# A change to a kernel

A Trainium2 kernel in Tile for eight cores. Each change is traced through the code before it is run; then its result is given, and at the end why.

## The inputs

From the reference program:

~~~python
kernel_name = 'mk_flamingo_gated_d1_seqx_r4_7c1413'
~~~

The reference program's inputs, by name, type and shape, before any split over the cores:

~~~text
x: bfloat16 [4, 512, 512]
ctx_2048: bfloat16 [4, 512, 512]
mask_Bx1xS2_ff0: bfloat16 [4, 1, 512]
g_xattn: bfloat16 [1]
g_ffn: bfloat16 [1]
L0_ffn_router: bfloat16 [512, 8]
L0_ffn_w_up_gate: bfloat16 [8, 512, 704]
L0_ffn_w_down: bfloat16 [8, 352, 512]
L0_ffn_shared_w_up_gate: bfloat16 [512, 2816]
L0_ffn_shared_w_down: bfloat16 [1408, 512]
~~~

## The kernel

This version passes the check below.

~~~python
import numpy as np
import ml_dtypes
import concourse.bass as bass
from concourse import mybir
from concourse.replica_groups import get_cc_xor_peer_info
BF = mybir.dt.bfloat16
F32 = mybir.dt.float32
ACT = mybir.ActivationFunctionType
OP = mybir.AluOpType
AX = mybir.AxisListType
GROUPS = [list(range(8))]
P = 128
D = 512
NE = 8
HID = 352
JS = 1408
CAP = 640
CT = 52
NCH = -(-P // CT)
PIECES = [(t, h, h + 256) for t in range(2) for h in (0, 256)]
EPS_LN = 1e-5
EPS_Q = 1e-12
FP8_MAX = 448.0
def input_shard_spec():
    return {
        "x": (("core_a", "core_b"), "hbm", None),
        "ctx_2048": (("core_a", "core_b"), None, None),
        "mask_Bx1xS2_ff0": (("core_a", "core_b"), None, None),
    }
def _consts(nc):
    c = np.zeros((P, 128 * 3 + NCH * CT), dtype=np.float32)
    c[:, 0:128] = np.eye(P)
    c[:, 128:256] = np.triu(np.ones((P, P)), 1)
    c[:, 256:384] = 1.0
    c[:, 384:] = np.arange(1, NCH * CT + 1)[None, :]
    cb = nc.inline_tensor(c.astype(ml_dtypes.bfloat16), name="const_bf")
    cf = nc.inline_tensor(np.eye(P, dtype=np.float32), name="const_f32")
    sel = np.zeros((8, 8, 128), dtype=np.float32)
    for p in range(8):
        sel[p, :p, :] = 1.0
    cs = nc.inline_tensor(sel.reshape(64, 128).astype(ml_dtypes.bfloat16), name="const_sel")
    return cb, cf, cs
def kernel(tc, ins, outs):
    nc = tc.nc
    V, S, G, T, Y = nc.vector, nc.scalar, nc.gpsimd, nc.tensor, nc.sync
    x_d = ins["x"].rearrange("b (t p) d -> p (b t) d", p=P)
    ctx_d = ins["ctx_2048"].rearrange("b (k p) d -> p (b k) d", p=P)
    bias_d = ins["mask_Bx1xS2_ff0"].rearrange("b o d -> (b o) d")
    router_d = ins["L0_ffn_router"].rearrange("(k p) e -> p k e", p=P)
    wug_d, wd_d = ins["L0_ffn_w_up_gate"], ins["L0_ffn_w_down"]
    swug_d, swd_d = ins["L0_ffn_shared_w_up_gate"], ins["L0_ffn_shared_w_down"]
    out_d = outs[0].rearrange("b s d -> (b s) d")
    cb_d, cf_d, cs_d = _consts(nc)
    def sync_dep(a, b):
        tc.add_manual_dep(
            a.ins, b.ins.name,
            mybir.DependencyInfo(mybir.DependencyClass.Sync, mybir.DependencyReason.DATA),
            reason="keep the DMA queue clear for the exchange")
    EP, EA, EV, EG = mybir.EngineType.PE, mybir.EngineType.Activation, mybir.EngineType.DVE, mybir.EngineType.Pool
    with tc.sbuf_pool(name="wts", bufs=1) as wp, tc.sbuf_pool(name="sb", bufs=1) as sb, \
            tc.sbuf_pool(name="rot", bufs=4) as rot, \
            tc.psum_pool(name="acc", bufs=1) as pacc, tc.psum_pool(name="mm", bufs=6) as pmm:
        def mm(name):
            return pmm.tile([P, 512], F32, name=name, tag="mm")
        def tl(name, shape, dt=F32, tag=None):
            return sb.tile(shape, dt, name=name, tag=tag or name)
        mxx, mxc, cnt = tl("mxx", [P, 1]), tl("mxc", [P, 1]), tl("cnt", [1, NE], BF)
        axx, axc, cnta = tl("axx", [P, 8, 1]), tl("axc", [P, 8, 1]), tl("cnta", [8, NE], BF)
        yo = tl("yo", [P, 2, D], BF)
        every = tl("every", [P, 7, 2, D], BF)
        with tc.collective(replica_groups=GROUPS, shared_outs=[axx[:], axc[:], cnta[:], every[:]], sems=3 + len(PIECES)) as cc, \
                tc.manual_schedule(engines={EP, EA, EV, EG}):
            sems = list(cc.sems)
            gx = tl("gx", [P, 2], BF)
            S.dma_start(out=gx[:, 0:1], in_=ins["g_xattn"][:].partition_broadcast(P))
            S.dma_start(out=gx[:, 1:2], in_=ins["g_ffn"][:].partition_broadcast(P))
            x = tl("x", [P, 2, D], BF)
            for t in range(2):
                Y.dma_start(out=x[:, t, :], in_=x_d[:, t, :])
            ca = tl("ca", [P, 2, 4, D], BF, "B")
            ctx, aC = ca[:, 0], ca[:, 1]
            for h in range(2):
                Y.dma_start(out=ctx[:, 2 * h:2 * h + 2, :], in_=ctx_d[:, 2 * h:2 * h + 2, :])
            idf = tl("idf", [P, P])
            Y.dma_start(out=idf[:], in_=cf_d[:])
            bias = tl("bias", [P, D], BF)
            Y.dma_start(out=bias[:], in_=bias_d.flatten().partition_broadcast(P))
            cb = tl("cb", [P, 384 + NCH * CT], BF)
            Y.dma_start(out=cb[:], in_=cb_d[:])
            idb, tri, ones, iota1 = cb[:, 0:128], cb[:, 128:256], cb[:, 256:384], cb[:, 384:384 + CT]
            router = tl("router", [P, 4, NE], BF)
            Y.dma_start(out=router[:], in_=router_d)
            swug = wp.tile([P, 4, 2 * JS], BF, name="swug")
            swd = wp.tile([P, 11, D], BF, name="swd")
            wug = wp.tile([P, 4, NE * 704 + 32], BF, name="wug")
            wd = wp.tile([P, NE, 3, D], BF, name="wd")
            swug_v = swug_d.rearrange("(k p) m -> p k m", p=P)
            V.memset(wug[:, :, NE * 704:], 0.0)
            def load_su(a, b):
                return [Y.dma_start(out=swug[:, :, a:b], in_=swug_v[:, :, a:b])]
            def load_e(e):
                return [
                    Y.dma_start(out=wug[:, :, e * 704:(e + 1) * 704], in_=wug_d[e].rearrange("(k p) m -> p k m", p=P)),
                    Y.dma_start(out=wd[:, e, 0:2, :], in_=wd_d[e, 0:256, :].rearrange("(k p) d -> p k d", p=P)),
                    Y.dma_start(out=wd[0:96, e, 2, :], in_=wd_d[e, 256:352, :]),
                ]
            load_su(0, 704)
            epsb = tl("epsb", [P, 1])
            V.memset(epsb[:], EPS_LN)
            onesf = tl("onesf", [P, P])
            V.memset(onesf[:], 1.0)
            S.preload_act_table(ACT.Sqrt)
            heb = [tl(f"he{i}", [P, 3, 2, 64], BF) for i in range(3)]
            Pw = tl("Pw", [P, 2, 4, 2, 64], BF)
            for h in heb:
                V.memset(h[:], 0.0)
            V.memset(Pw[:], 0.0)
            st, mv, rstd, xn = tl("st", [P, 2, 6]), tl("mv", [P, 2, 2]), tl("rstd", [P, 2]), tl("xn", [P, 2, D], F32, "A")
            pmx, dg = tl("pmx", [P, 2]), tl("dg", [P, 2, P])
            for t in range(2):
                V.bn_stats(st[:, t, :], x[:, t, :])
                V.bn_aggr(mv[:, t, :], st[:, t, :])
                S.activation(rstd[:, t:t + 1], mv[:, t, 1:2], ACT.Sqrt, bias=epsb[:])
            for t in range(2):
                V.reciprocal(rstd[:, t:t + 1], rstd[:, t:t + 1])
                V.tensor_scalar(xn[:, t, :], x[:, t, :], mv[:, t, 0:1], rstd[:, t:t + 1], op0=OP.subtract, op1=OP.mult)
            V.tensor_reduce(out=pmx[:, 0:1], in_=xn[:], axis=AX.XY, op=OP.max, apply_absolute_value=True)
            for h in range(2):
                S.activation(aC[:, 2 * h:2 * h + 2, :], ctx[:, 2 * h:2 * h + 2, :], ACT.Abs)
            def spread_a(w):
                V.tensor_scalar(dg[:, w, :], idf[:], pmx[:, w:w + 1], None, op0=OP.mult)
                p1 = mm(f"p1{w}")
                T.matmul(p1[:, 0:128], onesf[:], dg[:, w, :], start=True, stop=True)
                return p1
            def spread_b(p1, dst, out, sem):
                V.tensor_reduce(out=dst[:], in_=p1[:, 0:128], axis=AX.X, op=OP.max)
                inc = cc.remote_dma_broadcast_einops(out[:], dst[:], remote_sem=sem, repeat="R p f -> S p R f")
                trig = cc.last_trigger
                cc.wait_inc(sem, inc, acquire=[out[:]])
                return trig
            def warm(n):
                w = mm(f"warm{n}")
                for _ in range(n):
                    T.matmul(w[:], idb, aC[:, 0, :], start=True, stop=True)
            xnT = [mm("xnT0"), mm("xnT1")]
            for j in range(4):
                for t in range(2):
                    T.transpose(xnT[j // 2][:, (j % 2) * 256 + t * 128:(j % 2) * 256 + t * 128 + 128],
                                xn[:, t, j * 128:(j + 1) * 128], idf[:])
            aX = tl("aX", [P, 2, D], BF)
            for j in range(2):
                S.activation(aX[:, j, :], xnT[j][:], ACT.Abs)
            tg = tl("tg", [P, 2])
            S.preload_act_table(ACT.Silu)
            S.activation(tg[:], gx[:], ACT.Tanh)
            bg, xb = tl("bg", [P, D]), tl("xb", [P, 2, D])
            S.activation(bg[:], bias[:], ACT.Copy, scale=tg[:, 0:1])
            xq, cq = tl("xq", [P, 4, 256], BF), tl("cq", [P, 4, D], BF, "C")
            mX, mC = tl("mX", [P, 2, D], BF), tl("mC", [P, 4, D], BF)
            nidb = tl("nidb", [P, P], BF)
            p1x = spread_a(0)
            S.preload_act_table(ACT.Sqrt)
            f1, f2 = tl("f1", [P, 2, D], BF), tl("f2", [P, D], BF)
            V.tensor_tensor(f1[:], aC[:, 0:2, :], aC[:, 2:4, :], op=OP.max)
            V.tensor_tensor(f2[:], f1[:, 0, :], f1[:, 1, :], op=OP.max)
            trigx = spread_b(p1x, mxx, axx, sems[0])
            V.tensor_reduce(out=pmx[:, 1:2], in_=f2[:], axis=AX.X, op=OP.max)
            warm(3)
            p1c = spread_a(1)
            warm(5)
            rcs = tl("rcs", [P, NE])
            pr = mm("rcs")
            for k in range(4):
                T.matmul(pr[:, 0:NE], ones, router[:, k, :], start=(k == 0), stop=(k == 3))
            S.activation(rcs[:], pr[:, 0:NE], ACT.Copy)
            sc, sc20, iv, iv20, amx = (tl(n, [P, 2]) for n in ("sc", "sc20", "iv", "iv20", "amx"))
            def scales(w, src):
                o = slice(w, w + 1)
                V.tensor_reduce(out=amx[:, o], in_=src[:].rearrange("p r w -> p w r"), axis=AX.X, op=OP.max)
                V.tensor_scalar(iv20[:, o], amx[:, o], EPS_Q, 2.0 ** -20 / FP8_MAX, op0=OP.max, op1=OP.mult)
                V.tensor_scalar(iv[:, o], amx[:, o], EPS_Q, 1.0 / FP8_MAX, op0=OP.max, op1=OP.mult)
                V.reciprocal(sc20[:, o], iv20[:, o])
                V.reciprocal(sc[:, o], iv[:, o])
            def big(dst, ab, w):
                V.tensor_scalar(dst, ab, sc20[:, w:w + 1], 24576.0, op0=OP.mult, op1=OP.max)
            def shifted(src, m, w, name):
                tt = rot.tile([P, D], F32, name=name, tag="qt")
                V.scalar_tensor_tensor(tt[:], src, sc[:, w:w + 1], m, op0=OP.mult, op1=OP.add)
                return tt
            def back_pe(dst, tt, m, name):
                pq = mm(name)
                T.matmul(pq[:], nidb[:], m, start=True, stop=False)
                T.matmul(pq[:], idf[:], tt[:], start=False, stop=True)
                S.activation(dst, pq[:], ACT.Copy)
            scales(0, axx)
            V.tensor_scalar(nidb[:], idb, -1.0, None, op0=OP.mult)
            big(mX[:], aX[:], 0)
            trig1 = spread_b(p1c, mxc, axc, sems[1])
            for d in load_su(1408, 1792):
                sync_dep(d, trigx)
            loads = load_su(1792, 2112) + load_su(704, 1408) + load_su(2112, 2816)
            for e in range(NE):
                loads += load_e(e)
            loads.append(Y.dma_start(out=swd[:], in_=swd_d.rearrange("(k p) d -> p k d", p=P)))
            for d in loads:
                sync_dep(d, trig1)
            pid = nc.sync.partition_id()
            sel = tl("sel", [8, P], BF)
            Y.dma_start(out=sel[:], in_=cs_d[bass.ds(pid * 8, 8), :])
            G.tensor_tensor(xb[:, 0, :], x[:, 0, :], bg[:], op=OP.add)
            G.tensor_tensor(xb[:, 1, :], x[:, 1, :], bg[:], op=OP.add)
            pa = [pacc.tile([P, D], F32, name=f"xa{t}", tag=f"acc{t}") for t in range(2)]
            v3, t3 = tl("v3", [P, D]), tl("t3", [P, D])
            tx = [shifted(xnT[j][:], mX[:, j, :], 0, f"tx{j}") for j in range(2)]
            scales(1, axc)
            big(mC[:, 2:4, :], aC[:, 2:4, :], 1)
            S.activation(v3[:], ctx[:, 3, :], ACT.Copy, scale=sc[:, 1:2])
            for j in range(2):
                back_pe(xq[:, 2 * j:2 * j + 2, :].rearrange("p a b -> p (a b)"), tx[j], mX[:, j, :], f"qx{j}")
            G.tensor_tensor(t3[:], v3[:], mC[:, 3, :], op=OP.add)
            G.tensor_tensor(cq[:, 3, :], t3[:], mC[:, 3, :], op=OP.subtract)
            big(mC[:, 0:2, :], aC[:, 0:2, :], 1)
            tcs = [shifted(ctx[:, k, :], mC[:, k, :], 1, f"tc{k}") for k in range(3)]
            back_pe(cq[:, 0, :], tcs[0], mC[:, 0, :], "qc0")
            for k in (1, 2):
                V.tensor_tensor(cq[:, k, :], tcs[k][:], mC[:, k, :], op=OP.subtract)
            dq = tl("dq", [P, 1])
            V.scalar_tensor_tensor(dq[:], iv[:, 0:1], iv[:, 1:2], tg[:, 0:1], op0=OP.mult, op1=OP.mult)
            for t, k in [(t, k) for t in range(2) for k in (3, 0, 1, 2)]:
                T.matmul(pa[t][:], xq[:, k, t * 128:(t + 1) * 128], cq[:, k, :], start=(k == 3), stop=(k == 2))
            warm(3)
            x1, x1T = tl("x1", [P, 2, D]), tl("x1T", [P, 2, 2, D], BF, "A")
            st2, mv2, rstd2 = tl("st2", [P, 2, 6]), tl("mv2", [P, 2, 2]), tl("rstd2", [P, 2])
            xhi, xT = tl("xhi", [P, 2, D], BF), tl("xT", [P, 2, 4, 128], BF)
            def resid(t, a, b):
                V.scalar_tensor_tensor(x1[:, t, a:b], pa[t][:, a:b], dq[:], xb[:, t, a:b], op0=OP.mult, op1=OP.add)
            def ln2_s(t):
                V.bn_stats(st2[:, t, :], x1[:, t, :])
                V.bn_aggr(mv2[:, t, :], st2[:, t, :])
                S.activation(rstd2[:, t:t + 1], mv2[:, t, 1:2], ACT.Sqrt, bias=epsb[:])
            def norm(dst, t, a, b):
                V.tensor_scalar(dst[:, t, a:b], x1[:, t, a:b], mv2[:, t, 0:1], rstd2[:, t:t + 1], op0=OP.subtract, op1=OP.mult)
            def tr(src, dst, t, nm, a, b, on_act):
                pt = pmm.tile([P, b - a, 128], BF, name=f"pt{nm}{t}{a}", tag="mm")
                for j in range(a, b):
                    T.transpose(pt[:, j - a, :], src[:, t, j * 128:(j + 1) * 128], idb)
                if on_act:
                    S.activation(dst[:, t, a:b, :], pt[:], ACT.Copy)
                else:
                    V.tensor_copy(dst[:, t, a:b, :], pt[:])
            def tr32(t):
                pt = mm(f"x1T{t}")
                for j in range(4):
                    T.transpose(pt[:, j * 128:(j + 1) * 128], x1[:, t, j * 128:(j + 1) * 128], idf[:])
                S.activation(x1T[:, t, 0, :], pt[:], ACT.Copy)
                return pt
            resid(0, 0, D)
            ln2_s(0)
            resid(1, 0, 256)
            px = [tr32(0)]
            warm(3)
            V.reciprocal(rstd2[:, 0:1], rstd2[:, 0:1])
            norm(xhi, 0, 0, 256)
            norm(xhi, 0, 256, 512)
            tr(xhi, xT, 0, "h", 0, 2, True)
            resid(1, 256, 512)
            tr(xhi, xT, 0, "h", 2, 4, False)
            warm(1)
            ln2_s(1)
            S.preload_act_table(ACT.Silu)
            V.reciprocal(rstd2[:, 1:2], rstd2[:, 1:2])
            norm(xhi, 1, 0, D)
            def tr_low(t):
                V.tensor_tensor(x1T[:, t, 1, :], px[t][:], x1T[:, t, 0, :], op=OP.subtract)
            tr_low(0)
            hs = tl("hs", [P, 11, 256], BF)
            def su(t, m0):
                n = min(2, 11 - m0)
                pu = mm(f"su{t}{m0}")
                for i in range(n):
                    for gu in range(2):
                        o = pu[:, (gu * 2 + i) * 128:(gu * 2 + i) * 128 + 128]
                        c0 = gu * JS + (m0 + i) * 128
                        for k in range(4):
                            T.matmul(o, swug[:, k, c0:c0 + 128], xT[:, t, k, :], start=(k == 0), stop=(k == 3))
                sg = rot.tile([P, 256], BF, name=f"sg{t}{m0}", tag="sg")
                S.activation(sg[:, 0:n * 128], pu[:, 0:n * 128], ACT.Silu)
                V.tensor_tensor(hs[:, m0:m0 + n, t * 128:(t + 1) * 128],
                                sg[:, 0:n * 128].rearrange("p (a b) -> p a b", b=128),
                                pu[:, 256:256 + n * 128].rearrange("p (a b) -> p a b", b=128), op=OP.mult)
            lg, m8, i8f, w2 = tl("lg", [P, 2, NE]), tl("m8", [P, 2, 8]), tl("i8f", [P, 2, 2]), tl("w2", [P, 2, 2])
            i8 = tl("i8", [P, 2, 8], mybir.dt.uint32)
            M, M0, M1 = tl("M", [P, 2, NE], BF), tl("M0", [P, 2, NE]), tl("M1", [P, 2, NE])
            Wc, io8 = tl("Wc", [P, 2, NE]), tl("io8", [P, NE])
            def route_pe(t):
                pl = mm(f"lg{t}")
                for k in range(8):
                    T.matmul(pl[:, 0:NE], x1T[:, t, k // 4, (k % 4) * 128:(k % 4) * 128 + 128], router[:, k % 4, :],
                             start=(k == 0), stop=(k == 7))
                return pl
            def route_top(pl):
                for t in range(2):
                    V.tensor_scalar(M0[:, t, :], rcs[:], mv2[:, t, 0:1], None, op0=OP.mult)
                for t in range(2):
                    V.tensor_tensor(lg[:, t, :], pl[t][:, 0:NE], M0[:, t, :], op=OP.subtract)
                for t in range(2):
                    V.max(m8[:, t, :], lg[:, t, :])
                for t in range(2):
                    V.max_index(i8[:, t, :], m8[:, t, :], lg[:, t, :])
                V.tensor_tensor(w2[:, :, 0], m8[:, :, 0], m8[:, :, 1], op=OP.subtract)
                V.tensor_copy(i8f[:], i8[:, :, 0:2])
                V.tensor_tensor(w2[:, :, 1], w2[:, :, 0], rstd2[:], op=OP.mult)
                for t in range(2):
                    V.tensor_scalar(M0[:, t, :], io8[:], i8f[:, t, 0:1], None, op0=OP.is_equal)
                    V.tensor_scalar(M1[:, t, :], io8[:], i8f[:, t, 1:2], None, op0=OP.is_equal)
                V.tensor_tensor(M[:], M0[:], M1[:], op=OP.add)
                S.activation(w2[:, :, 1], w2[:, :, 1], ACT.Tanh, scale=0.5)
            w3, Mw, lpg, Wv = tl("w3", [P, 2, 2]), tl("Mw", [P, 2, NE]), tl("lpg", [P, 2, NE]), tl("Wv", [P, 2, NE])
            def route_w():
                for i, f in enumerate((0.5, -0.5)):
                    V.tensor_scalar(w3[:, :, i], w2[:, :, 1], f, 0.5, op0=OP.mult, op1=OP.add)
                for t in range(2):
                    V.tensor_scalar(Mw[:, t, :], M0[:, t, :], w3[:, t, 0:1], None, op0=OP.mult)
                for t in range(2):
                    V.scalar_tensor_tensor(Wc[:, t, :], M1[:, t, :], w3[:, t, 1:2], Mw[:, t, :], op0=OP.mult, op1=OP.add)
            def capacity():
                pb = mm("pb")
                T.matmul(pb[:, 0:NE], sel[:], cnta[:], start=True, stop=True)
                T.matmul(pb[:, NE:2 * NE], sel[:], cnta[:], start=True, stop=False)
                T.matmul(pb[:, NE:2 * NE], ones, M[:, 0, :], start=False, stop=True)
                V.tensor_tensor(lpg[:], lp[:], pb[:, 0:2 * NE].rearrange("p (a b) -> p a b", a=2), op=OP.add)
                V.scalar_tensor_tensor(Wv[:], lpg[:], float(CAP), Wc[:], op0=OP.is_lt, op1=OP.mult)
            def slots(dst, iota, t):
                V.tensor_tensor(dst[:, t, :, :], iota.unsqueeze(1).to_broadcast([P, NE, CT]),
                                lm[:, t, :].unsqueeze(2).to_broadcast([P, NE, CT]), op=OP.is_equal)
            V.tensor_scalar(io8[:], iota1[:, 0:NE], -1.0, None, op0=OP.add)
            su(0, 0)
            px.append(tr32(1))
            su(0, 2)
            tr_low(1)
            su(0, 4)
            pl = [route_pe(0), route_pe(1)]
            route_top(pl)
            tr(xhi, xT, 1, "h", 0, 4, False)
            su(0, 6)
            su(0, 8)
            pc = mm("pc")
            for t in range(2):
                T.matmul(pc[0:1, t * NE:(t + 1) * NE], ones[:, 0:1], M[:, t, :], start=True, stop=True)
            cn2, nmx, nmi = tl("cn2", [1, 2, NE]), tl("nmx", [1, 1]), tl("nmi", [1, 1], mybir.dt.int32)
            V.tensor_copy(cn2[:], pc[0:1, 0:2 * NE].rearrange("p (a b) -> p a b", a=2))
            V.tensor_tensor(cnt[:], cn2[:, 0, :], cn2[:, 1, :], op=OP.add)
            inc = cc.remote_dma_broadcast_einops(cnta[:], cnt[:], remote_sem=sems[2], repeat="R p f -> S (R p) f")
            cc.wait_inc(sems[2], inc, acquire=[cnta[:]])
            lp, lm, lmf = tl("lp", [P, 2, NE]), tl("lm", [P, 2, NE], BF), tl("lmf", [P, 2, NE])
            Pm = tl("Pm", [P, 2, NE, CT], BF)
            pp = mm("pp")
            for t in range(2):
                T.matmul(pp[:, t * NE:(t + 1) * NE], tri, M[:, t, :], start=True, stop=True)
            V.tensor_copy(lp[:], pp[:, 0:2 * NE].rearrange("p (a b) -> p a b", a=2))
            V.tensor_reduce(out=nmx[:], in_=cn2[:], axis=AX.XY, op=OP.max)
            V.scalar_tensor_tensor(lm[:], lp[:], 1.0, M[:], op0=OP.add, op1=OP.mult)
            V.tensor_copy(nmi[:], nmx[:])
            V.tensor_copy(lmf[:], lm[:])
            for t in range(2):
                slots(Pm, iota1, t)
                su(0, 10) if t == 0 else su(1, 0)
            most = nc.values_load(nmi[:], min_val=0, max_val=P,
                                  skip_runtime_bounds_check_because="a count of one tile's 128 tokens")
            XeT = tl("XeT", [P, 4, 4, 4, CT], BF)
            oe, Sc = tl("oe", [P, 2, 4, D], BF, "B"), tl("Sc", [P, 2, 4, 128], BF, "C")
            def gather(pm):
                for j in range(4):
                    for t in range(2):
                        pg = mm(f"pg{j}{t}")
                        T.matmul(pg[:, 0:NE * CT], xhi[:, t, j * 128:(j + 1) * 128], pm[:, t, :, :].rearrange("p a b -> p (a b)"),
                                 start=True, stop=True)
                        dst = XeT[:, j, :, 1:3, :] if t else XeT[:, j, :, 0:4:3, :]
                        src = pg[:, 0:NE * CT].rearrange("p (a b c) -> p a b c", a=4, b=2)
                        if t:
                            V.tensor_copy(dst, src)
                        else:
                            S.activation(dst, src, ACT.Copy)
            def up(e):
                pgt, put = mm(f"eg{e}"), mm(f"eu{e}")
                n = 2 * CT
                rhs = [XeT[:, k, e // 2, 2 * (e % 2):2 * (e % 2) + 2, :].rearrange("p a b -> p (a b)") for k in range(4)]
                for gu, pt in ((0, pgt), (1, put)):
                    for m in range(3):
                        c0 = e * 704 + gu * HID + m * 128
                        for k in range(4):
                            T.matmul(pt[:, m * n:(m + 1) * n], wug[:, k, c0:c0 + 128], rhs[k], start=(k == 0), stop=(k == 3))
                sg = rot.tile([P, 3 * n], BF, name=f"esg{e}", tag="esg")
                S.activation(sg[:], pgt[:, 0:3 * n], ACT.Silu)
                he = heb[e % 3]
                V.tensor_tensor(he[:, :, :, 0:CT], sg[:].rearrange("p (a b c) -> p a b c", a=3, b=2),
                                put[:, 0:3 * n].rearrange("p (a b c) -> p a b c", a=3, b=2), op=OP.mult)
            def down(e):
                po = mm(f"po{e}")
                for m in range(3):
                    kp = P if m < 2 else 96
                    T.matmul(po[:], heb[e % 3][0:kp, m, :, :].rearrange("p a b -> p (a b)"), wd[0:kp, e, m, :],
                             start=(m == 0), stop=(m == 2))
                S.activation(oe[0:64, e % 2, e // 2, :], po[0:64, :], ACT.Copy)
                V.tensor_copy(oe[64:128, 1 - e % 2, e // 2, :], po[64:128, :])
            def combine_w(pm, t):
                for q in range(2):
                    V.tensor_tensor(Pw[:, t, :, q ^ t, 0:CT], pm[:, t, q::2, :], Wv[:, t, q::2].unsqueeze(2).to_broadcast([P, 4, CT]), op=OP.mult)
            def combine_t(t):
                pt = pmm.tile([P, 4, 128], BF, name=f"ps{t}", tag="mm")
                for e in range(4):
                    T.transpose(pt[:, e, :], Pw[:, t, e, :, :].rearrange("p a b -> p (a b)"), idb)
                V.tensor_copy(Sc[:, t, :, :], pt[:])
            with tc.If(most > CT):
                route_w()
                capacity()
                io2, pm2 = tl("io2", [P, CT], BF), tl("pm2", [P, 2, CT], BF)
                pw2, sc2 = tl("pw2", [P, 2, 2, 64], BF), tl("sc2", [P, 2, 128], BF)
                xe2, oe2 = tl("xe2", [P, 4, 2, CT], BF), tl("oe2", [P, D], BF)
                V.memset(pw2[:], 0.0)
                he, n = heb[0], 2 * CT
                with tc.For_i(CT, NCH * CT, CT) as c:
                    with tc.For_i(0, NE) as e:
                        V.tensor_copy(io2[:], cb[:, bass.ds(384 + c, CT)])
                        for t in range(2):
                            V.tensor_scalar(pm2[:, t, :], io2[:], lmf[:, t, bass.ds(e, 1)], None, op0=OP.is_equal)
                            V.tensor_scalar(pw2[:, t, t, 0:CT], pm2[:, t, :], Wv[:, t, bass.ds(e, 1)], None, op0=OP.mult)
                        pg, ps = mm(f"xg"), pmm.tile([P, 2, 128], BF, name=f"xs", tag="mm")
                        for j in range(4):
                            for t in range(2):
                                T.matmul(pg[:, j * n + t * CT:j * n + (t + 1) * CT], xhi[:, t, j * 128:(j + 1) * 128], pm2[:, t, :],
                                         start=True, stop=True)
                        V.tensor_copy(xe2[:].rearrange("p a b c -> p (a b c)"), pg[:, 0:4 * n])
                        pgt, put = mm(f"xa"), mm(f"xb")
                        for gu, pt in ((0, pgt), (1, put)):
                            for m in range(3):
                                for k in range(4):
                                    T.matmul(pt[:, m * n:(m + 1) * n], wug[:, k, bass.ds(e * 704 + (gu * HID + m * 128), 128)],
                                             xe2[:, k, :, :].rearrange("p a b -> p (a b)"), start=(k == 0), stop=(k == 3))
                        sg = rot.tile([P, 3 * n], BF, name=f"xc", tag="esg")
                        S.activation(sg[:], pgt[:, 0:3 * n], ACT.Silu)
                        V.tensor_tensor(he[:, :, :, 0:CT], sg[:].rearrange("p (a b c) -> p a b c", a=3, b=2),
                                        put[:, 0:3 * n].rearrange("p (a b c) -> p a b c", a=3, b=2), op=OP.mult)
                        po = mm(f"xd")
                        for m in range(3):
                            kp = P if m < 2 else 96
                            T.matmul(po[:], he[0:kp, m, :, :].rearrange("p a b -> p (a b)"),
                                     wd[0:kp, bass.ds(e, 1), m, :].rearrange("p a b -> p (a b)"), start=(m == 0), stop=(m == 2))
                        S.activation(oe2[:], po[:], ACT.Copy)
                        for t in range(2):
                            T.transpose(ps[:, t, :], pw2[:, t, :, :].rearrange("p a b -> p (a b)"), idb)
                        V.tensor_copy(sc2[:], ps[:])
                        for t in range(2):
                            pe = mm(f"xe{t}")
                            T.matmul(pe[:], sc2[:, t, :], oe2[:], start=True, stop=True)
                            V.scalar_tensor_tensor(x1[:, t, :], pe[:], tg[:, 1:2], x1[:, t, :], op0=OP.mult, op1=OP.add)
            for m0 in (2, 4, 6):
                su(1, m0)
            gather(Pm)
            su(1, 8)
            su(1, 10)
            up(0)
            for e in range(1, NE + 1):
                if e < NE:
                    up(e)
                down(e - 1)
                if e == 2:
                    route_w()
                elif e == 3:
                    capacity()
                    combine_w(Pm, 0)
                elif e == 4:
                    combine_w(Pm, 1)
                elif e == 5:
                    combine_t(0)
                elif e == 6:
                    combine_t(1)
            for i, (t, a, b) in enumerate(PIECES):
                acc = pacc.tile([P, 512], F32, name=f"fin{i}", tag=f"acc{i % 2}")[:, 0:b - a]
                for m in range(11):
                    T.matmul(acc, hs[:, m, t * 128:(t + 1) * 128], swd[:, m, a:b], start=(m == 0), stop=False)
                for e in range(4):
                    T.matmul(acc, Sc[:, t, e, :], oe[:, t, e, a:b], start=False, stop=(e == 3))
                V.scalar_tensor_tensor(yo[:, t, a:b], acc, tg[:, 1:2], x1[:, t, a:b], op0=OP.mult, op1=OP.add)
            own = out_d[0:256, :].rearrange("(t p) d -> p t d", t=2)
            oth = out_d[256:2048, :].rearrange("(r t p) d -> p r t d", r=7, t=2)
            for arm in tc.SwitchCoreId([mybir.EngineType.Pool, mybir.EngineType.SP], n=256):
                r = arm.logical % 8
                if r:
                    pr = get_cc_xor_peer_info(arm.logical, r, node_id_4=arm.node_id_4)
                    for i, (t, a, b) in enumerate(PIECES):
                        cc.remote_dma(every[:, r - 1, t, a:b], yo[:, t, a:b], remote_sem=sems[3 + i], pid=pr.peer_pid,
                                      routing_id=pr.peer_routing_id, dma_engine_mask=pr.peer_dma_mask)
                else:
                    tot = 0
                    cc.wait_entry_barrier(synchronizes=[every[:]])
                    for k in range(1, 8):
                        pr = get_cc_xor_peer_info(arm.logical ^ k, k, node_id_4=arm.node_id_4)
                        tot += bin(pr.peer_dma_mask).count("1")
                    for i, (t, a, b) in enumerate(PIECES):
                        cc.wait_inc(sems[3 + i], tot, acquire=[every[:, :, t, a:b]])
                        Y.dma_start(out=own[:, t, a:b], in_=yo[:, t, a:b])
                        Y.dma_start(out=oth[:, :, t, a:b], in_=every[:, :, t, a:b])
~~~

## The check

Each version is built for the chip and then run in the instruction-level simulator with its race detector on. The run must end, and the outputs must be finite and agree with the reference within bounds. A version can fail by a data race, a semaphore race, a deadlock, NaN or inf, wrong values, a read of memory that it has not written, or a refusal by the build. The simulator fills memory that was never written with NaN and refuses most reads of bytes that still belong to an earlier tile. Tile gives a tile its slot at its first write; tiles of one tag take their slots in the order in which the code first writes them, while other ready work may be reordered; a deadlock over slots is found when the kernel is built. The race detector takes semaphore waits and drains, with what follows from them, as order. Queue order serves between TensorE's matmuls and transposes, except in the row-tile case below; on another engine it does not order a compute instruction's write after an earlier compute instruction's read, whatever the distance. It also counts as data races, when nothing orders them, two engines on one PSUM bank and 32-partition quadrant, reads included; two matmuls from different row tiles of one tiling mode into one bank and quadrant; and two Pool instructions in which different Q7 cores both read or both write the same 16 partitions, the cores being counted from each operand's start partition. A wait on an engine's compute instruction covers its earlier compute instructions. Most reads of SBUF or PSUM bytes last written under another tensor's name are refused, padding included.

## Change 1, to the kernel above

~~~diff
--- before.py
+++ after.py
@@ -62,6 +62,8 @@
             tc.psum_pool(name="acc", bufs=1) as pacc, tc.psum_pool(name="mm", bufs=6) as pmm:
         def mm(name):
             return pmm.tile([P, 512], F32, name=name, tag="mm")
+        def ab(i, name, shape=(P, 512), dt=F32):
+            return pacc.tile(list(shape), dt, name=name, tag=f"acc{i}")
         def tl(name, shape, dt=F32, tag=None):
             return sb.tile(shape, dt, name=name, tag=tag or name)
         mxx, mxc, cnt = tl("mxx", [P, 1]), tl("mxc", [P, 1]), tl("cnt", [1, NE], BF)
@@ -274,7 +276,7 @@
                 V.tensor_tensor(x1T[:, t, 1, :], px[t][:], x1T[:, t, 0, :], op=OP.subtract)
             tr_low(0)
             hs = tl("hs", [P, 11, 256], BF)
-            def su(t, m0):
+            def su_pe(t, m0):
                 n = min(2, 11 - m0)
                 pu = mm(f"su{t}{m0}")
                 for i in range(n):
@@ -283,11 +285,16 @@
                         c0 = gu * JS + (m0 + i) * 128
                         for k in range(4):
                             T.matmul(o, swug[:, k, c0:c0 + 128], xT[:, t, k, :], start=(k == 0), stop=(k == 3))
+                return pu
+            def su_act(t, m0, pu):
+                n = min(2, 11 - m0)
                 sg = rot.tile([P, 256], BF, name=f"sg{t}{m0}", tag="sg")
                 S.activation(sg[:, 0:n * 128], pu[:, 0:n * 128], ACT.Silu)
                 V.tensor_tensor(hs[:, m0:m0 + n, t * 128:(t + 1) * 128],
                                 sg[:, 0:n * 128].rearrange("p (a b) -> p a b", b=128),
                                 pu[:, 256:256 + n * 128].rearrange("p (a b) -> p a b", b=128), op=OP.mult)
+            def su(t, m0):
+                su_act(t, m0, su_pe(t, m0))
             lg, m8, i8f, w2 = tl("lg", [P, 2, NE]), tl("m8", [P, 2, 8]), tl("i8f", [P, 2, 2]), tl("w2", [P, 2, 2])
             i8 = tl("i8", [P, 2, 8], mybir.dt.uint32)
             M, M0, M1 = tl("M", [P, 2, NE], BF), tl("M0", [P, 2, NE]), tl("M1", [P, 2, NE])
@@ -323,8 +330,7 @@
                     V.tensor_scalar(Mw[:, t, :], M0[:, t, :], w3[:, t, 0:1], None, op0=OP.mult)
                 for t in range(2):
                     V.scalar_tensor_tensor(Wc[:, t, :], M1[:, t, :], w3[:, t, 1:2], Mw[:, t, :], op0=OP.mult, op1=OP.add)
-            def capacity():
-                pb = mm("pb")
+            def capacity(pb):
                 T.matmul(pb[:, 0:NE], sel[:], cnta[:], start=True, stop=True)
                 T.matmul(pb[:, NE:2 * NE], sel[:], cnta[:], start=True, stop=False)
                 T.matmul(pb[:, NE:2 * NE], ones, M[:, 0, :], start=False, stop=True)
@@ -357,14 +363,14 @@
             pp = mm("pp")
             for t in range(2):
                 T.matmul(pp[:, t * NE:(t + 1) * NE], tri, M[:, t, :], start=True, stop=True)
+            V.tensor_reduce(out=nmx[:], in_=cn2[:], axis=AX.XY, op=OP.max)
             V.tensor_copy(lp[:], pp[:, 0:2 * NE].rearrange("p (a b) -> p a b", a=2))
-            V.tensor_reduce(out=nmx[:], in_=cn2[:], axis=AX.XY, op=OP.max)
+            V.tensor_copy(nmi[:], nmx[:])
             V.scalar_tensor_tensor(lm[:], lp[:], 1.0, M[:], op0=OP.add, op1=OP.mult)
-            V.tensor_copy(nmi[:], nmx[:])
             V.tensor_copy(lmf[:], lm[:])
-            for t in range(2):
-                slots(Pm, iota1, t)
-                su(0, 10) if t == 0 else su(1, 0)
+            su(0, 10)
+            su(1, 0)
+            pus = [su_pe(1, m0) for m0 in (2, 4)]
             most = nc.values_load(nmi[:], min_val=0, max_val=P,
                                   skip_runtime_bounds_check_because="a count of one tile's 128 tokens")
             XeT = tl("XeT", [P, 4, 4, 4, CT], BF)
@@ -413,7 +419,7 @@
                 V.tensor_copy(Sc[:, t, :, :], pt[:])
             with tc.If(most > CT):
                 route_w()
-                capacity()
+                capacity(ab(0, "xpb"))
                 io2, pm2 = tl("io2", [P, CT], BF), tl("pm2", [P, 2, CT], BF)
                 pw2, sc2 = tl("pw2", [P, 2, 2, 64], BF), tl("sc2", [P, 2, 128], BF)
                 xe2, oe2 = tl("xe2", [P, 4, 2, CT], BF), tl("oe2", [P, D], BF)
@@ -425,13 +431,13 @@
                         for t in range(2):
                             V.tensor_scalar(pm2[:, t, :], io2[:], lmf[:, t, bass.ds(e, 1)], None, op0=OP.is_equal)
                             V.tensor_scalar(pw2[:, t, t, 0:CT], pm2[:, t, :], Wv[:, t, bass.ds(e, 1)], None, op0=OP.mult)
-                        pg, ps = mm(f"xg"), pmm.tile([P, 2, 128], BF, name=f"xs", tag="mm")
+                        pg = ab(0, "xg")
                         for j in range(4):
                             for t in range(2):
                                 T.matmul(pg[:, j * n + t * CT:j * n + (t + 1) * CT], xhi[:, t, j * 128:(j + 1) * 128], pm2[:, t, :],
                                          start=True, stop=True)
                         V.tensor_copy(xe2[:].rearrange("p a b c -> p (a b c)"), pg[:, 0:4 * n])
-                        pgt, put = mm(f"xa"), mm(f"xb")
+                        pgt, put = ab(0, "xa"), ab(1, "xb")
                         for gu, pt in ((0, pgt), (1, put)):
                             for m in range(3):
                                 for k in range(4):
@@ -441,21 +447,25 @@
                         S.activation(sg[:], pgt[:, 0:3 * n], ACT.Silu)
                         V.tensor_tensor(he[:, :, :, 0:CT], sg[:].rearrange("p (a b c) -> p a b c", a=3, b=2),
                                         put[:, 0:3 * n].rearrange("p (a b c) -> p a b c", a=3, b=2), op=OP.mult)
-                        po = mm(f"xd")
+                        po = ab(0, "xd")
                         for m in range(3):
                             kp = P if m < 2 else 96
                             T.matmul(po[:], he[0:kp, m, :, :].rearrange("p a b -> p (a b)"),
                                      wd[0:kp, bass.ds(e, 1), m, :].rearrange("p a b -> p (a b)"), start=(m == 0), stop=(m == 2))
                         S.activation(oe2[:], po[:], ACT.Copy)
+                        ps = ab(1, "xs", (P, 2, 128), BF)
                         for t in range(2):
                             T.transpose(ps[:, t, :], pw2[:, t, :, :].rearrange("p a b -> p (a b)"), idb)
                         V.tensor_copy(sc2[:], ps[:])
                         for t in range(2):
-                            pe = mm(f"xe{t}")
+                            pe = ab(t, f"xe{t}")
                             T.matmul(pe[:], sc2[:, t, :], oe2[:], start=True, stop=True)
                             V.scalar_tensor_tensor(x1[:, t, :], pe[:], tg[:, 1:2], x1[:, t, :], op0=OP.mult, op1=OP.add)
-            for m0 in (2, 4, 6):
-                su(1, m0)
+            slots(Pm, iota1, 0)
+            su_act(1, 2, pus[0])
+            slots(Pm, iota1, 1)
+            su_act(1, 4, pus[1])
+            su(1, 6)
             gather(Pm)
             su(1, 8)
             su(1, 10)
@@ -467,7 +477,7 @@
                 if e == 2:
                     route_w()
                 elif e == 3:
-                    capacity()
+                    capacity(mm("pb"))
                     combine_w(Pm, 0)
                 elif e == 4:
                     combine_w(Pm, 1)
~~~

### Trace

1. Hunks in order.
 - A helper `ab(i, name, shape, dt)` makes tiles in pool `acc`, tags `acc0`/`acc1`, one slot each.
 - `su` is split into `su_pe` (matmuls into an `mm` tile `pu`) and `su_act` (Silu to `sg`, product into `hs`); `su` calls both.
 - `capacity` takes its PSUM tile as an argument.
 - The `nmx` reduce and `nmi` copy move up around the `lp` copy. `slots(Pm, ...)` leaves this place. `su(0, 10)` and `su(1, 0)` stay, and `su_pe(1, 2)`, `su_pe(1, 4)` are issued before `values_load`.
 - In the `If`: `xpb`, `xg`, `xa`, `xd`, `xe0` use `acc0`; `xb`, `xs`, `xe1` use `acc1`. Tile `ps` is made later.
 - After the `If`: slots 0, `su_act(1,2)`, slots 1, `su_act(1,4)`, `su(1,6)`.
 - The later call becomes `capacity(mm("pb"))`.

2. Name `ab`: does it clash? `big(dst, ab, w)` has a parameter `ab`, local to that function, so calls of `big` use the passed AP. No other binding of `ab` is printed. `list(shape)` gives `[P, 512]` or `[P, 2, 128]`. The tile names `xa`, `xb`, `xd`, `xe0`, `xe1` differ from `xa0`, `xa1` of `pa`, and `xpb` is new. The helper is legal Python and each name is distinct.

3. PSUM space. `mm` has 6 banks, `acc0` and `acc1` one each: 8, which is all the Trainium skill's PSUM page gives per partition. `[P, 2, 128]` BF16 is 512 bytes, padded to a bank, so the tag size stays 2 KiB. No growth.

4. Split `su`. For `su(0, 10)`, n = min(2, 1) = 1; matmuls write columns 0:128 and 256:384, and `su_act` recomputes the same n and reads exactly 0:128 and 256:384. For m0 = 2 and 4, n = 2 and columns 0:512 are all written. Coverage of `hs` for t = 1: m0 = 0, 2, 4, 6, 8, 10, giving m 0 to 10, all before the `fin` matmuls. No piece is lost or doubled.

5. Operands of the early `su_pe(1, 2)` and `su_pe(1, 4)`: `xT[:, 1, ...]` is written by `tr(xhi, xT, 1, "h", 0, 4, False)`, which precedes `su(0, 6)`. `swug` columns up to 4·128+256 = 768 and 1408 + 768 = 2176 come from loads issued earlier; the Tile dependencies order them. Both are written before the read.

6. `mm` slots, since two tiles now stay live across the `If`. First writes near there: `su06`, `su08`, `pc`, `pp`, `su010`, `su10`, `su12`, `su14`. At `su14`, the tile six back is `su08`, whose Silu and product were issued before `pc`. `pc` is read by the `cn2` copy and `pp` by the `lp` copy, neither waiting on a later matmul. Then `su12` and `su14` hold two slots and four are left. Could the branch need one? Every `mm` in the branch is replaced; `xg`, `xs`, `xa`, `xb`, `xd`, `xe{t}` and `capacity`'s tile are all `ab`. The branch asks for none.

7. After the `If`: `su_act(1, 2, pus[0])` and `su_act(1, 4, pus[1])` read before `su(1, 6)` writes its tile, and `gather` follows. Even in ring order, `su16` reuses `pc`, then `pg00`, `pg01`, `pg10`, `pg11` reuse `pp`, `su010`, `su10`, `su12`, and all readers of those are earlier in program order. No cycle through a held slot.

8. `acc` slots, first-write order. `acc0`: `xa0`, `xpb`, `xg`, `xa`, `xd`, `xe0`, `fin0`, `fin2`. `acc1`: `xa1`, `xb`, `xs`, `xe1`, `fin1`, `fin3`. `xa0`'s last reader is `resid(0, 0, D)` and `xa1`'s is `resid(1, 256, 512)`, both long before. `xpb` is read by the `lpg` add; the `Wv` instruction reads only SBUF. That add comes before the loops.

9. One trip of the inner loop, c = 52, e = 0. `xg` in `acc0` receives 8 blocks of 52 columns, 416 = 4n. The copy to `xe2` reads 416. Then `xa` in `acc0`: does PE overwrite `xg` too soon? Its matmuls need `xe2`, the result of that very copy, and the slot's release waits on it too. `xb` goes to `acc1`. Silu reads `xa[0:312]`; the product reads `xb[0:312]`, both filled by three 104-column blocks. `xd` in `acc0` needs `he`, which follows `sg`, so Silu has finished reading `xa`. ACT reads `xd` into `oe2`.

10. Same trip, second half. Why `ps` moved: `xs` needs `acc1` free of `xb`, whose reader is the product on DVE, already issued. Transposes fill both 128-column halves, and `sc2` reads both. `xe0` in `acc0` waits on `oe2`'s ACT read, and its operands include `oe2`. `xe1` in `acc1` waits on the `sc2` copy, also an operand. DVE reads `xe0` while PE writes `xe1`: different banks, so the skill's rule on one bank and quadrant is not met.

11. Had `ps` stayed at the top as an `acc1` tile, would it matter? Its first write is after `xd` anyway, as the transposes have not moved. The slot goes at first write, so order `xb`, `xs`, `xe1` holds.

12. Middle trip (c = 104, e = 3) and last (c = 104, e = 7; 156 is the bound): the body is the same code, and its first tile `xg` meets `xe0` of the trip before. The loop's back edge is a drain with an all-engine barrier, so DVE's reads of `xe0` and `xe1` are done. The tiles `su12`/`su14` are untouched by any trip, their banks belonging to `mm`. Each trip enters with both `acc` slots free.

13. Accumulation groups in `xpb`: the first matmul starts columns 0:8, the second starts 8:16 and clears the bank's bits, and the third adds onto 8:16 where bits were set. Columns 0:8 are complete by then and keep their data. The Trainium skill says `first_mm` clears bits only, so the values are the same in the new bank. `pus` groups are complete before the branch, with each group closed before the next start in its bank.

14. `Pm` moved past the `If`. Who reads it before? Only `gather(Pm)` and `combine_w`, both later. `lm` has its own tag; the branch reads `lmf` and does not write `lm` or `iota1` in `cb`. `slots` for t = 0 and 1 covers all of `Pm`, so both halves are written before `gather`.

15. Reordered DVE lines: `nmx` reads `cn2`, written earlier; `nmi` reads `nmx` with the `lp` copy between. DVE same-engine read-after-write needs a semaphore by the skill, and Tile generates those. `lm` still follows `lp`, and `lmf` follows `lm`. `values_load(nmi[:])` waits on a copy that depends on `pc`, not on the new `su_pe` tiles, so no engine waits in a circle.

16. The branch not taken: `fin0` waits for the release of tiles traced inside the branch. Tile makes the waits around its own control flow, as it must for any tile traced in such a block; the printed lines add no manual wait. `rot` tags `sg` and `esg` keep four slots, and their readers are issued directly after each writer. The `cc` semaphores are not touched, `sems[2]` included.

17. Weighing. No hunk loses a write, aliases a live bank or reorders a read before its writer. The riskiest access is the read of `pus[0]`/`pus[1]` after a branch with loops; it closes because the branch takes only `ab(...)` tiles while those two keep `mm` slots until `su_act`. The second is the four-fold reuse of `acc0` in the loop, closed by data chains `xe2`, `he`, `oe2`. The forecast is a pass, with some doubt left over unseen tile handling across the branch.

Verdict before the run: it passes the check (chance of passing: 88 in 100).

### Result

The version passed the check.

## Why change 1 passed

A near version deadlocked:

~~~text
concourse.bass_interp.DeadlockException: Deadlock detected!
Tile pb_647 (needed by I-640, BassTileConditionalBlock from kernel.py::419) is waiting for a slot of tag 'mm' of pool 'mm' (bufs=6); only 2 of that tag's slots are held (by su12_596, su14_613), but this control-flow block can't start until as many are free as its body uses.
If the tiles on a line above must be live at the same time, raise bufs= for their tag or give some of them another tag.
Core 0, ins I-743, InstTensorTensor from kernel.py::339 deadlocked waiting for instruction I-640, BassTileConditionalBlock from kernel.py::419 to start in instruction I-743
[cut]
~~~

From that version to this one (the hunks that bear on the fault; one other is left out):

~~~diff
--- before.py
+++ after.py
@@ -63,4 +63,6 @@
         def mm(name):
             return pmm.tile([P, 512], F32, name=name, tag="mm")
+        def ab(i, name, shape=(P, 512), dt=F32):
+            return pacc.tile(list(shape), dt, name=name, tag=f"acc{i}")
         def tl(name, shape, dt=F32, tag=None):
             return sb.tile(shape, dt, name=name, tag=tag or name)
@@ -329,6 +331,5 @@
                 for t in range(2):
                     V.scalar_tensor_tensor(Wc[:, t, :], M1[:, t, :], w3[:, t, 1:2], Mw[:, t, :], op0=OP.mult, op1=OP.add)
-            def capacity():
-                pb = mm("pb")
+            def capacity(pb):
                 T.matmul(pb[:, 0:NE], sel[:], cnta[:], start=True, stop=True)
                 T.matmul(pb[:, NE:2 * NE], sel[:], cnta[:], start=True, stop=False)
@@ -419,5 +420,5 @@
             with tc.If(most > CT):
                 route_w()
-                capacity()
+                capacity(ab(0, "xpb"))
                 io2, pm2 = tl("io2", [P, CT], BF), tl("pm2", [P, 2, CT], BF)
                 pw2, sc2 = tl("pw2", [P, 2, 2, 64], BF), tl("sc2", [P, 2, 128], BF)
@@ -431,5 +432,5 @@
                             V.tensor_scalar(pm2[:, t, :], io2[:], lmf[:, t, bass.ds(e, 1)], None, op0=OP.is_equal)
                             V.tensor_scalar(pw2[:, t, t, 0:CT], pm2[:, t, :], Wv[:, t, bass.ds(e, 1)], None, op0=OP.mult)
-                        pg, ps = mm(f"xg"), pmm.tile([P, 2, 128], BF, name=f"xs", tag="mm")
+                        pg = ab(0, "xg")
                         for j in range(4):
                             for t in range(2):
@@ -437,5 +438,5 @@
                                          start=True, stop=True)
                         V.tensor_copy(xe2[:].rearrange("p a b c -> p (a b c)"), pg[:, 0:4 * n])
-                        pgt, put = mm(f"xa"), mm(f"xb")
+                        pgt, put = ab(0, "xa"), ab(1, "xb")
                         for gu, pt in ((0, pgt), (1, put)):
                             for m in range(3):
@@ -447,5 +448,5 @@
                         V.tensor_tensor(he[:, :, :, 0:CT], sg[:].rearrange("p (a b c) -> p a b c", a=3, b=2),
                                         put[:, 0:3 * n].rearrange("p (a b c) -> p a b c", a=3, b=2), op=OP.mult)
-                        po = mm(f"xd")
+                        po = ab(0, "xd")
                         for m in range(3):
                             kp = P if m < 2 else 96
@@ -453,9 +454,10 @@
                                      wd[0:kp, bass.ds(e, 1), m, :].rearrange("p a b -> p (a b)"), start=(m == 0), stop=(m == 2))
                         S.activation(oe2[:], po[:], ACT.Copy)
+                        ps = ab(1, "xs", (P, 2, 128), BF)
                         for t in range(2):
                             T.transpose(ps[:, t, :], pw2[:, t, :, :].rearrange("p a b -> p (a b)"), idb)
                         V.tensor_copy(sc2[:], ps[:])
                         for t in range(2):
-                            pe = mm(f"xe{t}")
+                            pe = ab(t, f"xe{t}")
                             T.matmul(pe[:], sc2[:, t, :], oe2[:], start=True, stop=True)
                             V.scalar_tensor_tensor(x1[:, t, :], pe[:], tg[:, 1:2], x1[:, t, :], op0=OP.mult, op1=OP.add)
~~~

The risk is slots of tag `mm`, which has `bufs=6`. `pus = [su_pe(1, m0) for m0 in (2, 4)]` fills two tiles before `tc.If(most > CT)`, and their readers, `su_act(1, 2, pus[0])` and `su_act(1, 4, pus[1])`, stand after it. So `su12` and `su14` stay held across the whole block.

The deciding rule comes from the message: a control-flow block cannot start "until as many are free as its body uses". In the near version the block still takes `pb`, `xg`, `xs`, `xa`, `xb`, `xd`, `xe0` and `xe1` from `mm`, and four free slots were not enough. I-743, by the line numbers of the hunks the `V.tensor_tensor` in `slots`, stands after the block and waits for I-640 to start. The readers in `su_act` stand behind the block too, and I-640 waits for the slots that they would release. How many slots the builder counts for the body is not printed.

Here `ab(...)` puts all eight tiles in `acc0` and `acc1`, so the block asks `mm` for nothing. Those two slots are free: `pa` was last read in `resid`, and the `fin` tiles come later. Within one trip of the inner loop each reuse follows its reader through `xe2`, `he`, `oe2` or `sc2`, and between trips the back edge is a barrier.

In the kernel before the change, `su(1, 2)` and `su(1, 4)` stood whole after the block, so none of their tiles was held.

On a chip. No chip run of this version is shown, and a pass in the simulator leaves that open.

The trace in hindsight. Step 6 decided it: two slots stay held, four are left, and the branch "asks for none". It did not state the rule that the block must have its slots before it starts, yet the fact it found satisfies that rule.

In the ring order of step 7, `pg11` takes the slot of `su12`, whose reader `su_act(1, 2, pus[0])` comes earlier, so that step's conclusion stands.

Step 2 is false in "each name is distinct": `xb` also names the SBUF tile of `tl("xb", [P, 2, D])`. The kernel before the change already had both names, so nothing turned on it.

Step 16 rested on unseen builder handling of tiles traced inside the block. The pass settles that doubt, and the doubt over the branch in step 17, for the build and, in the simulator, for the way the run took; whether it took the branch is not printed.

To carry over. When a change keeps tiles live across a `tc.If` or loop block, count the slots of their tag that remain free against what the block's body takes from that tag. The block cannot start until those slots are free, and under `tc.manual_schedule`, readers placed after it on the listed engines cannot release them.
